# Final expert weights (high half of w3, all of w2) loaded one expert at a time, paced by the last two attention batches, with the matching waits on the tensor engine

A Trainium2 kernel in raw Bass, reviewed for correctness before it was run.

## The reference

~~~python
import numpy as np
import jax
import jax.numpy as jnp
def _softmax(x, axis=-1):
    return jax.nn.softmax(x, axis=axis)
def _gelu(x):
    return jax.nn.gelu(x, approximate=True)
def _silu(x):
    return jax.nn.silu(x)
def _sigmoid(x):
    return jax.nn.sigmoid(x)
def _layernorm(x, axis=-1, eps=1e-05):
    m = jnp.mean(x, axis=axis, keepdims=True)
    v = jnp.var(x, axis=axis, keepdims=True)
    return (x - m) / jnp.sqrt(v + eps)
def _scatter_add(tgt, idx, src, axis=0):
    return tgt.at[idx].add(src)
def _segment_sum(src, seg, n):
    return jax.ops.segment_sum(src, seg, n)
kernel_name = 'mk_flamingo_gated_d1_seqx_r4_3b7e6b'
def setup_inputs(seed: int=0):
    np.random.seed(seed)
    _w = jnp.asarray
    def _rec_inputs():
        import jax
        import jax.numpy as jnp
        _rk = jax.random.key(seed)
        x = 7.22e-05 + 1 * jax.random.normal(jax.random.fold_in(_rk, 1), (32, 112, 256), jnp.float32)
        _lenS = 112 - jax.random.randint(jax.random.fold_in(_rk, 7), (32,), 0, max(1, 112 // 4) + 1, jnp.int32)
        _lenS2 = 375 - jax.random.randint(jax.random.fold_in(_rk, 8), (32,), 0, max(1, 375 // 4) + 1, jnp.int32)
        _ctx_1024P = jax.random.normal(jax.random.fold_in(_rk, 11), (32, 16, 256), jnp.float32)
        _ctx_1024c = jax.random.dirichlet(jax.random.fold_in(_rk, 511), 0.3 * jnp.ones((16,), jnp.float32), (32, 375))
        _ctx_1024t = jnp.einsum('bsk,bkd->bsd', _ctx_1024c, _ctx_1024P)
        _ctx_1024t = _ctx_1024t * jax.lax.rsqrt(jnp.mean(jnp.square(_ctx_1024t)) + 1e-12) * 0.953939
        ctx_1024 = 4.13588e-05 + 0.999923 * (_ctx_1024t + 0.3 * jax.random.normal(jax.random.fold_in(_rk, 611), (32, 375, 256), jnp.float32))
        _g = jax.random.normal(jax.random.fold_in(_rk, 9001), (2, 1), jnp.float32)
        _g = jnp.sign(_g) * jnp.maximum(jnp.abs(_g), 1.0) + (_g == 0) * 1.0
        g_xattn = _g[0]
        g_ffn = _g[1]
        return (x, ctx_1024, g_xattn, g_ffn)
    x, ctx_1024, g_xattn, g_ffn = _rec_inputs()
    def _L0_xattn_setup():
        import jax, jax.numpy as jnp
        import numpy as np
        EMB = 256
        HEADS = 16
        HEAD_DIM = EMB // HEADS
        key = jax.random.key(seed)
        ks = jax.random.split(key, 11)
        B, S = (4, 512)
        scale = 1.0 / np.sqrt(EMB)
        inp = {'query': jax.random.normal(ks[0], (B, S, EMB), jnp.float32), 'key': jax.random.normal(ks[1], (B, S, EMB), jnp.float32), 'value': jax.random.normal(ks[2], (B, S, EMB), jnp.float32), 'Wq': jax.random.normal(ks[3], (EMB, EMB), jnp.float32) * scale, 'bq': jnp.zeros((EMB,), jnp.float32), 'Wk': jax.random.normal(ks[4], (EMB, EMB), jnp.float32) * scale, 'bk': jnp.zeros((EMB,), jnp.float32), 'Wv': jax.random.normal(ks[5], (EMB, EMB), jnp.float32) * scale, 'bv': jnp.zeros((EMB,), jnp.float32), 'Wo': jax.random.normal(ks[6], (EMB, EMB), jnp.float32) * scale, 'bo': jnp.zeros((EMB,), jnp.float32)}
        return inp
    _L0_xattn_all = _L0_xattn_setup()
    _L0_xattn_in = {k: v for k, v in _L0_xattn_all.items() if k in ('Wq', 'bq', 'Wk', 'bk', 'Wv', 'bv', 'Wo', 'bo')}
    del _L0_xattn_all
    def _L0_ffn_setup():
        import jax, jax.numpy as jnp
        import numpy as np
        B, S, D = (4, 512, 256)
        E, K = (8, 2)
        H = 352
        key = jax.random.key(seed)
        kx, kr, k1, k2, k3 = jax.random.split(key, 5)
        s = 0.02
        return {'x': jax.random.normal(kx, (B, S, D), dtype=jnp.float32), 'w_router': jax.random.normal(kr, (E, D), dtype=jnp.float32) * s, 'w1': jax.random.normal(k1, (E, D, H), dtype=jnp.float32) * s, 'w2': jax.random.normal(k2, (E, H, D), dtype=jnp.float32) * s, 'w3': jax.random.normal(k3, (E, D, H), dtype=jnp.float32) * s}
    _L0_ffn_all = _L0_ffn_setup()
    _L0_ffn_in = {k: v for k, v in _L0_ffn_all.items() if k in ('w_router', 'w1', 'w2', 'w3')}
    del _L0_ffn_all
    return {'x': x, 'ctx_1024': ctx_1024, 'g_xattn': g_xattn, 'g_ffn': g_ffn, 'L0_xattn_Wq': _L0_xattn_in['Wq'], 'L0_xattn_bq': _L0_xattn_in['bq'], 'L0_xattn_Wk': _L0_xattn_in['Wk'], 'L0_xattn_bk': _L0_xattn_in['bk'], 'L0_xattn_Wv': _L0_xattn_in['Wv'], 'L0_xattn_bv': _L0_xattn_in['bv'], 'L0_xattn_Wo': _L0_xattn_in['Wo'], 'L0_xattn_bo': _L0_xattn_in['bo'], 'L0_ffn_w_router': _L0_ffn_in['w_router'], 'L0_ffn_w1': _L0_ffn_in['w1'], 'L0_ffn_w2': _L0_ffn_in['w2'], 'L0_ffn_w3': _L0_ffn_in['w3']}
def reference(x, ctx_1024, g_xattn, g_ffn, L0_xattn_Wq, L0_xattn_bq, L0_xattn_Wk, L0_xattn_bk, L0_xattn_Wv, L0_xattn_bv, L0_xattn_Wo, L0_xattn_bo, L0_ffn_w_router, L0_ffn_w1, L0_ffn_w2, L0_ffn_w3):
    import jax
    import jax.numpy as jnp
    def _L0_xattn_ref(query, key, value, Wq, bq, Wk, bk, Wv, bv, Wo, bo):
        import jax, jax.numpy as jnp
        import numpy as np
        EMB = 256
        HEADS = 16
        HEAD_DIM = EMB // HEADS
        B, S, E = query.shape
        H, D = (HEADS, HEAD_DIM)
        def split_heads(x):
            return x.reshape(B, -1, H, D).transpose(0, 2, 1, 3)
        Q = split_heads(query @ Wq + bq)
        K = split_heads(key @ Wk + bk)
        V = split_heads(value @ Wv + bv)
        scores = jnp.einsum('bhqd,bhkd->bhqk', Q, K) / jnp.sqrt(jnp.float32(D))
        attn = jax.nn.softmax(scores, axis=-1)
        out = jnp.einsum('bhqk,bhkd->bhqd', attn, V)
        out = out.transpose(0, 2, 1, 3).reshape(B, S, E)
        return out @ Wo + bo
    def _L0_ffn_ref(x, w_router, w1, w2, w3):
        import jax, jax.numpy as jnp
        import numpy as np
        B, S, D = (4, 512, 256)
        E, K = (8, 2)
        H = 352
        bsz, seqlen, dim = x.shape
        xf = x.reshape(-1, dim)
        scores = jax.nn.softmax(xf @ w_router.T, axis=-1)
        expert_weights, expert_indices = jax.lax.top_k(scores, K)
        h = jax.nn.silu(jnp.einsum('td,edh->eth', xf, w1)) * jnp.einsum('td,edh->eth', xf, w3)
        y = jnp.einsum('eth,ehd->etd', h, w2)
        y_t = jnp.swapaxes(y, 0, 1)
        sel = jnp.take_along_axis(y_t, expert_indices[:, :, None], axis=1)
        out = jnp.sum(expert_weights[:, :, None] * sel, axis=1)
        return out.reshape(bsz, seqlen, dim)
    x = x + jnp.tanh(g_xattn[0]) * _L0_xattn_ref(_layernorm(x, axis=-1), ctx_1024, ctx_1024, L0_xattn_Wq, L0_xattn_bq, L0_xattn_Wk, L0_xattn_bk, L0_xattn_Wv, L0_xattn_bv, L0_xattn_Wo, L0_xattn_bo)
    x = x + jnp.tanh(g_ffn[0]) * _L0_ffn_ref(_layernorm(x, axis=-1), L0_ffn_w_router, L0_ffn_w1, L0_ffn_w2, L0_ffn_w3)
    return x
_drawn_inputs = setup_inputs
def setup_inputs(seed=0):
    import zlib
    import numpy as np
    out = dict(_drawn_inputs(seed))
    spreads = {'L0_xattn_bq': (0.0, 0.488),
     'L0_xattn_bk': (0.0, 0.8),
     'L0_xattn_bv': (0.0, 0.1),
     'L0_xattn_bo': (0.0, 0.1)}
    factors = {'L0_ffn_w_router': 8.0, 'L0_ffn_w1': 8.0, 'L0_ffn_w2': 8.0, 'L0_ffn_w3': 8.0}
    for name, (base, spread) in spreads.items():
        noise = np.random.default_rng([zlib.crc32(name.encode()), seed]).standard_normal(out[name].shape)
        drawn = base * np.exp(spread * noise) if base else spread * noise
        out[name] = jnp.asarray(drawn.astype(out[name].dtype))
    for name, factor in factors.items():
        out[name] = (out[name] * factor).astype(out[name].dtype)
    return out
~~~

## The kernel before

This version passed the check below.

Parts that the change does not touch are left out, as marked.

~~~python
import concourse.bass as bass
from concourse import mybir
from concourse.alu_op_type import AluOpType as ALU
from contextlib import ExitStack
def flamingo(nc, x, ctx_kv, g_xattn, g_ffn, Wq, bq, Wk, bk, Wv, bv, Wo, bo, w_router, w1, w2, w3, out):
    f32, f32r, i32, bf16 = mybir.dt.float32, mybir.dt.float32r, mybir.dt.int32, mybir.dt.bfloat16
    ACT, AX = mybir.ActivationFunctionType, mybir.AxisListType
    B, SQ, EMB = x.shape
    SK = ctx_kv.shape[2]
    HEADS, HD = 16, EMB // 16
    KC = 3
    KW = SK // KC
    P = 128
    DC = EMB // P
    PAIRS = HEADS // 2
    SKP = SK + 1
    QW = 2 * SQ
    KQ = SKP + QW
    LN_EPS = 1e-5
    ONE_ROW = 96
    NSLOT = 3
    NX = 16
    GB = 4
    NG = B // GB
    NE, _, F = w1.shape
    TOK = B * SQ
    TOP = 2
    FC = (F + P - 1) // P
    TILES = TOP * TOK // P + NE - 1
    PER_E = TOK // P
    ROWS = (NE * PER_E + NE) * P
    EARLY, SNAP = 28, 4
    TW = 64
    NS = 3
    NXG, NY = 6, 4
    NI, NIS, GATE = 16, 8, 19
    xn_dram = nc.dram_tensor("xn_scratch", (TOK + P, EMB), f32, kind="Internal").ap()
    table = nc.dram_tensor("slot_table", (ROWS, 2), i32, kind="Internal").ap()
    ctx = ExitStack()
    late = ExitStack()
    with ctx, late:
        def sb(name, shape, dt=f32):
            return ctx.enter_context(nc.sbuf_tensor(name, shape, dt))
        def sem(name):
            return ctx.enter_context(nc.semaphore(name))
# ... lines 46 to 61 left out
        KLO, QHI, KHI, QLO = 0, SKP, KQ, KQ + SKP
# ... lines 63 to 65 left out
        NP = 14
# ... lines 67 to 96 left out
        split = late.enter_context(nc.sbuf_tensor("split", [P, 2, DC, 2 * KQ], f32r))
        stack = late.enter_context(nc.sbuf_tensor("stack", [ONE_ROW + 1, NSLOT, PAIRS, KQ], f32r))
        late.close()
        w2_sb, w3_hi = sb("w2_sb", [P, FC, NE, EMB]), sb("w3_hi", [P, NE, F])
        xg, xg_t = sb("xg", [P, NXG, EMB]), sb("xg_t", [P, NS, DC, P])
        silu, h, h_t = sb("silu", [P, F]), sb("h", [P, FC * P]), sb("h_t", [P, FC, P])
        y = sb("y", [P, NY, EMB])
        ps = ctx.enter_context(nc.psum_tensor("ps", [P, 8, 512], f32))
        WARM = 56
        MAXB, EXPB, PVB, BA, BB_, BC = 0, 2, 4, 5, 6, 7
        XTB, AB, BB, HTB, YB = 0, 1, 2, 3, 4
# ... lines 108 to 110 left out
        s_ctx = [sem(f"s_ctx{n}") for n in range(NSLOT)]
        s_stack = [sem(f"s_stack{n}") for n in range(NSLOT)]
        s_stack_gp = sem("s_stack_gp")
        s_nmrow = [[sem(f"s_nmrow{h}{n}") for n in range(NSLOT)] for h in range(2)]
        s_msk, s_tanh, s_bog, s_link = sem("s_msk"), sem("s_tanh"), sem("s_bog"), sem("s_link")
        s_half1, s_ln1, s_rs1, s_rstd1 = (sem(n) for n in ("s_half1", "s_ln1", "s_rs1", "s_rstd1"))
# ... lines 117 to 119 left out
        s_split0, s_one, s_vpad = sem("s_split0"), sem("s_one"), sem("s_vpad")
        s_met_sp, s_met_gp = sem("s_met_sp"), sem("s_met_gp")
        s_xn, s_xn_ps, s_xn_t, s_xb = sem("s_xn"), sem("s_xn_ps"), sem("s_xn_t"), sem("s_xb")
        s_k_ps, s_khi, s_klo = sem("s_k_ps"), sem("s_khi"), sem("s_klo")
        s_q_ps, s_q_raw, s_qhi, s_qlo = (sem(n) for n in ("s_q_ps", "s_q_raw", "s_qhi", "s_qlo"))
        s_v_ps, s_v = sem("s_v_ps"), sem("s_v")
        s_max_ps, s_max, s_nm_ps, s_nm_t = (sem(n) for n in ("s_max_ps", "s_max", "s_nm_ps", "s_nm_t"))
        s_exp_ps, s_exp, s_pv, s_pv_t = (sem(n) for n in ("s_exp_ps", "s_exp", "s_pv", "s_pv_t"))
        s_ot_ps, s_rsum, s_o_nat, s_on_ps, s_o_t = (sem(n) for n in ("s_ot_ps", "s_rsum", "s_o_nat", "s_on_ps", "s_o_t"))
        s_o_ps, s_x2, s_st2 = sem("s_o_ps"), sem("s_x2"), sem("s_st2")
# ... lines 130 to 139 left out
        s_tot, s_map = sem("s_tot"), sem("s_map")
        s_w13, s_w2 = sem("s_w13"), sem("s_w2")
        s_idx_in = [sem(f"s_idx_in{n}") for n in range(NIS)]
        s_xg = [sem(f"s_xg{n}") for n in range(NXG)]
# ... lines 144 to 146 left out
        FIRST, LAST = -3, B
        MAX_IN = (0, 1, 2, 3, 5, 7, 9, 10)
        MAP_AT = [(GB * SNAP + n, k) for n, k in ((8, 2), (9, 1), (9, 2), (9, 5), (9, 8), (10, 2), (11, 2), (12, 1), (12, 2), (12, 8), (13, 1), (13, 2))]
        SPARE = 32 * DC + 16 * (B - GB * (SNAP + 1))
        LG, RK, CT = 384, 400, 440
        UNITS = [list(range(n, n + GB)) for n in range(0, B, GB)]
        NU = len(UNITS)
        def routed_in(i):
            if i == B - 1:
                return NU - 2
            return (i - 6) // GB if i >= 6 and (i - 6) % GB == 0 and (i - 6) // GB < NU - 2 else None
        def settled_in(i):
            return (i - 7) // GB if i >= 7 and (i - 7) % GB == 0 and (i - 7) // GB < NU - 2 else None
        def placed_before(u):
            return TOP * sum(len(UNITS[n]) for n in range(u % 2, u, 2))
        def placed(n, g):
            return 16 * TOP * sum(len(UNITS[u]) for u in range(g, n, 2))
        def wait(eng, s, v):
            if v > 0:
                eng.wait_ge(s, v)
        def place_of(n):
            return (n - B) % NSLOT
        def max_banks(c, t):
            if c == 0 and t % 2:
                return EXPB, EXPB + 1
            return (BB_, BC) if c == B - 1 and t in (3, 5) else (MAXB, MAXB + 1)
        def stacked(n):
            return 256 * (n // NSLOT + 1) - (96 if n % NSLOT == 0 else 0)
        def live(n):
            return n if 0 <= n < B else None
        def xrow(n):
            return xa[:, n % NX, :]
        def bc_e(ap):
            return ap.rearrange("p (b o) -> p b o", o=1).broadcast_to([SQ, GB, NE])
        def bc_b(ap):
            return ap.rearrange("p (o e) -> p o e", o=1).broadcast_to([SQ, GB, NE])
        block = ctx.enter_context(nc.Block())
        @block.sync
        def _(sp):
            def load_ctx(b):
                wait(sp, s_v_ps, KC * (b - NSLOT + 1))
                sp.dma_start(ctx_t[:, b % NSLOT, :, :], ctx_kv[b, :, :].rearrange("(c p) s -> p c s", p=P)).then_inc(s_ctx[b % NSLOT], 16)
            def load_x(g):
                if g >= 4:
                    wait(sp, s_xn2, GB * (g - 3))
                    for n in range(GB):
                        wait(sp, s_x2st[n], 16 * (g - 3))
                sp.dma_start(xa[:, GB * g % NX:GB * g % NX + GB, :], x[GB * g:GB * g + GB, :, :].rearrange("b q d -> q b d")).then_inc(s_x[g % 4], 16)
            load_x(0)
            sp.dma_start(wq_sb[:, :, :], Wq.rearrange("(k p) n -> p k n", p=P)).then_inc(s_wq, 16)
            load_ctx(0)
            sp.dma_start(wk_sb[:, :, :], Wk.rearrange("(k p) n -> p k n", p=P)).then_inc(s_wk, 16)
            sp.dma_start(bq_sb[:, :], bq.rearrange("(k p) -> p k", p=P), allow_slow_non_contiguous=True).then_inc(s_wq, 16)
            sp.dma_start(bk_sb[:, :], bk.rearrange("(k p) -> p k", p=P), allow_slow_non_contiguous=True).then_inc(s_wk, 16)
            sp.dma_start(wv_sb[:, :, :], Wv.rearrange("(k p) n -> p k n", p=P)).then_inc(s_wv, 16)
            load_ctx(1)
            load_ctx(2)
            def store_x2(b):
                wait(sp, s_st2, b + 1)
                sp.dma_start(out[SQ * b:SQ * b + SQ, :], xrow(b)).then_inc(s_x2st[b % GB], 16)
            def store_xn2(r):
                if r == GB * (SNAP + 1):
                    sp.wait_ge(s_spare, SPARE)
                sp.wait_ge(s_xn2 if r < B - 1 else s_xn2_end, min(r + 1, B - 1) if r < B - 1 else 1)
                sp.dma_start(xn_dram[SQ * r:SQ * r + SQ, :], xn2[:, r % GB, :]).then_inc(s_xn2st[r % GB], 16)
            def load_idx(t):
                at = sp.value_load(s_idx[0:1, t:t + 1], min_val=0, max_val=ROWS // P - 1)
                wait(sp, s_idx_in[t % NIS], 16 * (t // NIS))
                sp.dma_start(idx[:, t % NI, :], table.rearrange("(t p) c -> t p c", p=P)[bass.ds(at, 1), :, :].rearrange("t p c -> p (t c)")
                             ).then_inc(s_idx_in[t % NIS], 16)
            def load_w2(c):
                n = min(P, F - P * c)
                sp.dma_start(w2_sb[0:n, c, :, :], w2[:, P * c:P * c + n, :].rearrange("e p d -> p e d")).then_inc(s_w2, 16)
            for i in range(FIRST, LAST + 1):
                s, a = live(i + 2), live(i + 3)
                if i == LAST - 2:
                    sp.wait_ge(s_map, 1)
                    for g in range(2):
                        sp.wait_ge(s_scat[g], placed(SNAP + 1, g))
                    sp.sem_inc(s_met_sp, 1)
                    for t in range(NIS):
                        load_idx(t)
                if i == LAST - 1:
                    sp.wait_ge(s_exp_ps, 12 * (B - 2))
                    sp.sem_inc(s_met_sp, 1)
                    sp.wait_ge(s_stack[(B - 1) % NSLOT], stacked(B - 1))
                    sp.wait_ge(s_nmrow[0][(B - 1) % NSLOT], 32 * ((B - 1) // NSLOT + 1))
                    sp.dma_start(w3_hi[:, :, :], w3[:, P:2 * P, :].rearrange("e p f -> p e f")).then_inc(s_w13, 16)
                    load_w2(0)
                if s is not None:
                    if s < 2:
                        sp.wait_ge(s_split0, 1)
                    wait(sp, s_exp_ps, 12 * (s - NSLOT + 1))
                    src, dst = split[:, s % 2, :, :].bitcast(f32), stack[:, place_of(s), :, :].bitcast(f32)
                    def from_high(g):
                        rows, pr = slice(32 * g, 32 * g + 32), slice(DC * g, DC * g + DC)
                        sp.dma_start(dst[0:32, pr, 0:SKP], src[rows, :, KHI:KHI + SKP]).then_inc(s_stack[s % NSLOT], 16)
                        sp.dma_start(dst[0:32, pr, SKP:KQ], src[rows, :, QHI:QHI + QW]).then_inc(s_stack[s % NSLOT], 16)
                    def from_low(g):
                        rows, pr = slice(32 * g, 32 * g + 32), slice(DC * g, DC * g + DC)
                        sp.dma_start(dst[32:64, pr, :], src[rows, :, KLO:KLO + KQ]).then_inc(s_stack[s % NSLOT], 16)
                        sp.dma_start(dst[64:96, pr, :], src[rows, :, KHI:KHI + KQ]).then_inc(s_stack[s % NSLOT], 16)
                    if s == 0:
                        sp.wait_ge(s_qlo, 1)
                        sp.wait_ge(s_khi, DC)
                        for g in range(3):
                            from_high(g)
                        sp.wait_ge(s_klo, DC)
                        for g in range(2):
                            from_low(g)
                    else:
                        wait(sp, s_klo, DC * (s + 1))
                        sp.sem_inc(s_met_sp, 1)
                        wait(sp, s_qlo, s + 1)
                        for g in range(4):
                            from_high(g)
                            from_low(g)
                if a is not None and NSLOT - 1 <= a < B - 1:
                    load_ctx(a + 1)
                if live(i - 2) is not None:
                    store_x2(i - 2)
                if live(i - 3) is not None:
                    store_xn2(i - 3)
                if i == -1:
                    load_x(2)
                if i == 2:
                    load_x(3)
                if i == 1:
                    sp.wait_ge(s_pad, 2)
                    sp.dma_start(table.rearrange("(p n) c -> p (n c)", n=256), pad_tab[:, :, :, :].rearrange("p a b c -> p (a b c)")).then_inc(s_tab0, 16)
                    for n in range(DC):
                        sp.dma_start(out[TOK:TOK + P, P * n:P * n + P], ident[:, :]).then_inc(s_spare, 16)
                        sp.dma_start(xn_dram[TOK:TOK + P, P * n:P * n + P], ident[:, :]).then_inc(s_spare, 16)
                if 1 <= i <= B - GB * (SNAP + 1):
                    n = GB * (SNAP + 1) + i - 1
                    sp.dma_start(xn_dram[SQ * n:SQ * n + SQ, :], x[n, :, :]).then_inc(s_spare, 16)
                if i == 3:
                    sp.wait_ge(s_tab0, 16)
                if 3 <= i < 15:
                    e2 = (i - 3) % 4 * 2
                    src, dst, k = ((w1, w1_sb[:, 0], 0), (w1, w1_sb[:, 1], 1), (w3, w3_lo, 0))[(i - 3) // 4]
                    sp.dma_start(dst[:, e2:e2 + 2, :], src[e2:e2 + 2, P * k:P * k + P, :].rearrange("e p f -> p e f")).then_inc(s_w13, 16)
                if i >= 8 and i % GB == 0 and i // GB + 2 < NG:
                    load_x(i // GB + 2)
                if i == LAST - 1:
                    sp.wait_ge(s_nmrow[1][(B - 1) % NSLOT], 32 * ((B - 1) // NSLOT + 1))
                    for c in range(1, FC):
                        load_w2(c)
                    for t in range(NIS, NI):
                        load_idx(t)
            store_xn2(B - 2)
            store_x2(B - 1)
            store_xn2(B - 1)
            for t in range(TILES):
                sp.wait_ge(s_add[t % NIS], 16 * (t // NIS + 1))
                sp.sem_inc(s_done, 1)
                if t + NI < EARLY:
                    load_idx(t + NI)
                if t == GATE:
                    sp.wait_ge(s_map, 2)
                    for g in range(2):
                        sp.wait_ge(s_scat[g], placed(NU, g))
                    sp.sem_inc(s_met_sp, 1)
                    for n in range(EARLY, NI + GATE - 3):
                        load_idx(n)
                elif t > GATE and t + NI - 4 < TILES:
                    load_idx(t + NI - 4)
        @block.gpsimd
        def _(gp):
            gp.memset(ident[:, :], 0.0).then_inc(s_ident, 1)
            gp.memset(head_rows[:, :], 1.0).then_inc(s_heads, 1)
            gp.wait_ge(s_ident, 1)
            gp.affine_select(out=ident[:, :], in_=ident[:, :], compare_op=ALU.not_equal, fill=1.0, base=0,
                             pattern=[[-1, P]], channel_multiplier=1).then_inc(s_ident, 1)
            gp.wait_ge(s_heads, 1)
            gp.affine_select(out=head_rows[:, :], in_=head_rows[:, :], compare_op=ALU.is_ge, fill=0.0, base=0,
                             pattern=[[-HD, 8]], channel_multiplier=1).then_inc(s_heads, 1)
            gp.wait_ge(s_heads, 2)
            gp.affine_select(out=head_rows[:, :], in_=head_rows[:, :], compare_op=ALU.is_ge, fill=0.0, base=HD - 1,
                             pattern=[[HD, 8]], channel_multiplier=-1).then_inc(s_heads, 1)
            for m in (KLO, KHI):
                last = gp.memset(split[:, :, :, m + SK:m + SKP].bitcast(f32), 0.0)
            last.then_inc(s_split0, 1)
            gp.wait_ge(s_split0, 1)
            for n in range(NSLOT):
                gp.memset(stack[ONE_ROW:ONE_ROW + 1, n, :, 0:SKP].bitcast(f32), 1.0).then_inc(s_one, 1)
            gp.wait_ge(s_one, NSLOT)
            gp.memset(v_sb[:, :, :, :, HD:HD + 1], 1.0).then_inc(s_vpad, 1)
            gp.wait_ge(s_vpad, 1)
            gp.wait_ge(s_msk, 1)
            def nm_rows(c, half):
                wait(gp, s_nm_t, 2 * c + half + 1)
                wait(gp, s_exp_ps, 12 * (c - NSLOT + 1))
                gp.sem_inc(s_met_gp, 1)
                dst = stack[ONE_ROW:ONE_ROW + 1, place_of(c), 4 * half:4 * half + 4, :].bitcast(f32)
                for h in range(2):
                    gp.dma_start(dst[:, :, SKP + SQ * h:SKP + SQ * h + SQ],
                                 negmax_t[4 * h:4 * h + 4, half, :].bitcast(f32)).then_inc(s_nmrow[half][c % NSLOT], 16)
            def stack_first():
                src, dst = split[:, 0, :, :].bitcast(f32), stack[:, place_of(0), :, :].bitcast(f32)
                gp.wait_ge(s_qlo, 1)
                gp.wait_ge(s_khi, DC)
                rows, pr = slice(96, 128), slice(3 * DC, 4 * DC)
                gp.dma_start(dst[0:32, pr, 0:SKP], src[rows, :, KHI:KHI + SKP]).then_inc(s_stack_gp, 16)
                gp.dma_start(dst[0:32, pr, SKP:KQ], src[rows, :, QHI:QHI + QW]).then_inc(s_stack_gp, 16)
                gp.dma_start(dst[64:96, pr, :], src[rows, :, KHI:KHI + KQ]).then_inc(s_stack_gp, 16)
                gp.wait_ge(s_klo, DC)
                gp.dma_start(dst[32:64, pr, :], src[rows, :, KLO:KLO + KQ]).then_inc(s_stack_gp, 16)
                rows, pr = slice(64, 96), slice(2 * DC, 3 * DC)
                gp.dma_start(dst[32:64, pr, :], src[rows, :, KLO:KLO + KQ]).then_inc(s_stack_gp, 16)
                gp.dma_start(dst[64:96, pr, :], src[rows, :, KHI:KHI + KQ]).then_inc(s_stack_gp, 16)
            def place(u, j, k):
                gp.wait_ge(s_slots, u + 1)
                gp.sem_inc(s_met_gp, 1)
                gp.indirect_dma_start(table, bass.IndirectOffsetOnAxis(ap=slots_i[:, u % 2, GB * k + j:GB * k + j + 1], axis=0),
                                      pay[:, UNITS[u][j], k, :], None).then_inc(s_scat[u % 2], 16)
            def queries(a):
# ... lines 364 to 367 left out
                if a >= 2:
                    gp.sem_inc(s_met_gp, 1)
                    gp.wait_ge(s_stack[(a - 2) % NSLOT], stacked(a - 2))
                for h in range(2):
                    mask = q_mask[:, h:h + 1].broadcast_to([P, DC * SQ]).rearrange("p (k q) -> p k q", k=DC)
# ... lines 373 to 378 left out
            def step(i):
# ... lines 380 to 384 left out
                if r is not None:
                    gp.wait_ge(s_rstd2, r + 1)
                    wait(gp, s_xn2_ps, r - GB + 1)
                    gp.sem_inc(s_met_gp, 1)
                    wait(gp, s_xn2st[r % GB], 16 * (r // GB))
                    gp.tensor_scalar(xn2[:, r % GB, :], xrow(r), mv2[:, r % 2, 0:1], rstd2[:, r % 2:r % 2 + 1], ALU.subtract, ALU.mult).then_inc(s_xn2, 1)
                if i == B - 1:
                    gp.wait_ge(s_exp_ps, 12 * (B - 1))
                    gp.memset(h_end, 0.0).then_inc(s_hpad, 1)
                    stored(GB * (SNAP + 1))
# ... lines 395 to 414 left out
                if u is not None:
                    gp.wait_ge(s_exp_ps, 12 * b + 9)
                    gp.sem_inc(s_met_gp, 1)
                    place(u, j, 1)
                if i == FIRST:
# ... lines 420 to 425 left out
                if i == 1:
# ... lines 427 to 430 left out
                    gp.affine_select(out=before[:, :], in_=before[:, :], compare_op=ALU.is_gt, fill=0.0, base=0,
                                     pattern=[[1, SQ]], channel_multiplier=-1).then_inc(s_shape, 1)
            h_end = h[:, F:FC * P]
            def stored(n_batches):
                for n in range(GB):
                    gp.wait_ge(s_xn2st[n], 16 * (n_batches // GB))
                    gp.wait_ge(s_x2st[n], 16 * (n_batches // GB))
                gp.sem_inc(s_met_gp, 1)
            def gather(t):
                gp.wait_ge(s_idx_in[t % NIS], 16 * (t // NIS + 1))
                wait(gp, s_xg_ps, t - NXG + 1)
                gp.sem_inc(s_met_gp, 1)
                gp.indirect_dma_start(xg[:, t % NXG, :], None, xn_dram, bass.IndirectOffsetOnAxis(ap=idx[:, t % NI, 0:1], axis=0)
                                      ).then_inc(s_xg[t % NXG], 16)
            def add(t):
# ... lines 446 to 448 left out
                gp.wait_ge(s_y, t + 1)
                gp.sem_inc(s_met_gp, 1)
                gp.indirect_dma_start(out, bass.IndirectOffsetOnAxis(ap=idx[:, t % NI, 0:1], axis=0), y[:, t % NY, :], None,
                                      compute_op=ALU.add).then_inc(s_add[t % NIS], 16)
            AHEAD = 4
            for i in range(FIRST, LAST):
                step(i)
            step(LAST)
            for t in range(0, TILES + 1):
                if t + AHEAD == EARLY:
# ... lines 459 to 468 left out
        def _(act):
# ... lines 470 to 508 left out
            def step(i):
# ... lines 510 to 512 left out
                for k in range(12):
# ... lines 514 to 519 left out
                    if b is not None:
                        n, reader = 12 * b + k, 12 * b + k - NP
                        act.wait_ge(s_exp_ps, n + 1)
                        if reader >= 0:
                            act.wait_ge(s_pv, reader // 3 + 1)
# ... lines 525 to 541 left out
                    if k in ((7, 9) if i == FIRST else (4, 9)) and a is not None:
                        m = k // 9
                        act.wait_ge(s_k_ps, DC * a + m + 1)
                        if a >= 2:
                            act.wait_ge(s_stack[(a - 2) % NSLOT], stacked(a - 2))
                        act.activation(split[:, a % 2, m, KHI:KHI + SK], ps[:, BB_ if m else BC, 0:SK], ACT.Identity, bias=bk_sb[:, m:m + 1]).then_inc(s_khi, 1)
                    if k == 6 and c is not None:
# ... lines 549 to 572 left out
            def negmax_out(c, half, bank):
                act.wait_ge(s_nm_ps, 2 * c + half + 1)
                if c > 0:
                    act.wait_ge(s_nmrow[half][(c - 1) % NSLOT], 32 * ((c - 1) // NSLOT + 1))
                act.activation(negmax_t[:, half, :], ps[0:8, bank, 0:SQ], ACT.Copy).then_inc(s_nm_t, 1)
            def third_batch():
# ... lines 579 to 585 left out
                last.then_inc(s_q_raw, 1)
                act.wait_ge(s_stack[0], stacked(0))
                act.wait_ge(s_stack_gp, 96)
                for m in range(DC):
                    act.wait_ge(s_k_ps, 2 * DC + m + 1)
                    act.activation(split[:, 0, m, KHI:KHI + SK], ps[:, BB_ if m else BC, 0:SK], ACT.Identity, bias=bk_sb[:, m:m + 1]).then_inc(s_khi, 1)
            for i in range(FIRST, LAST):
                step(i)
                if i == -2:
# ... lines 595 to 611 left out
            for t in range(TILES + 1):
# ... lines 613 to 618 left out
                if t > 0:
                    act.wait_ge(s_h_ps, t)
                    wait(act, s_y_ps, t - 1)
                    act.activation(h_t[:, :, :], ps[:, HTB, 0:FC * P], ACT.Copy).then_inc(s_h_t, 1)
                if t == 3:
                    norm_turned(B - 1)
# ... lines 625 to 637 left out
        def _(dve):
# ... lines 639 to 668 left out
            def route(u, part):
                n = len(UNITS[u])
                first, nn = UNITS[u][0], n * NE
                lgu, eq, lg2 = lg[:, u % 2, 0:n, :], r_eq[:, 0:n, :], r_lg2[:, 0:n, :]
                top, top2, col, inv = r_max[:, 0:n], r_max2[:, 0:n], r_col[:, 0:n], r_inv[:, 0:n]
# ... lines 674 to 717 left out
                if part == 7:
                    gate = pay[:, first:first + n, :, 1].bitcast(f32)
                    link(dve.tensor_scalar(gate[:, :, 0], inv, tanh_g[:, 1:2], None, ALU.mult))
                    link(dve.scalar_tensor_tensor(out=gate[:, :, 1], in0=exp2, scalar=tanh_g[:, 1:2], in1=inv, op0=ALU.mult, op1=ALU.mult))
# ... lines 722 to 879 left out
            def early_map(part):
# ... lines 881 to 887 left out
                if part == 3:
                    link(dve.tensor_scalar(taken_c[:, :], ct_b[:, :], float(EARLY), None, ALU.min))
                    dve.memset(taken[:, NE:NE + 1], 0.0)
                if part == 4:
# ... lines 892 to 912 left out
            def late_map(part):
# ... lines 914 to 930 left out
                if part == 2:
# ... lines 932 to 936 left out
                    link(dve.scalar_tensor_tensor(out=s_tile[:, 0:rest], in0=w_pad[:, 0:rest], scalar=pad_at[:, :], in1=s_tile[:, 0:rest], op0=ALU.mult, op1=ALU.add))
                    link(dve.scalar_tensor_tensor(out=w_tile[:, 0:rest], in0=w_tile[:, 0:rest], scalar=n_pad[:, :], in1=tile_no[:, 0:rest], op0=ALU.add, op1=ALU.min))
                    link(dve.tensor_scalar(w_tile[:, 0:rest], w_tile[:, 0:rest], float(EARLY), None, ALU.add))
                    dve.tensor_copy(e_idx[:, EARLY:TILES], e_tile[:, 0:rest])
# ... lines 941 to 967 left out
            def take_logits(r):
                dve.wait_ge(s_lg_ps, r + 1)
                dve.tensor_copy(lg[:, r // GB % 2, r % GB, :], ps[0:SQ, BB_, LG:LG + NE]).then_inc(s_lg, 1)
            for i in range(FIRST, LAST):
                step(i)
            polish2(B - 2)
# ... lines 974 to 1012 left out
        def _(pe):
# ... lines 1014 to 1016 left out
            def exps(b, k):
# ... lines 1018 to 1022 left out
                if k % 6 == 0:
                    pe.wait_ge(s_nmrow[k // 6][b % NSLOT], 32 * (b // NSLOT + 1))
                wait(pe, s_exp, 12 * b + k - 1)
                for m in range(2):
                    p = 2 * g + m
                    last = pe.matmul(ps[0:KW, EXPB + k % 2, QW * m:QW * m + QW],
                                     stack[:, place_of(b), p, KW * ch:KW * ch + KW], stack[:, place_of(b), p, SKP:KQ], start=True, stop=True)
                last.then_inc(s_exp_ps, 1)
            def values(b, g):
                pe.wait_ge(s_exp, 12 * b + 3 * g + 3)
# ... lines 1033 to 1044 left out
            def maxes(c, t):
                if t == 0:
                    pe.wait_ge(s_stack[c % NSLOT], stacked(c))
                if t == 0 and c == 0:
                    pe.wait_ge(s_stack_gp, 96)
# ... lines 1050 to 1242 left out
                            pe.wait_ge(s_cum, SNAP + 1)
                            pe.matmul(ps[0:1, BB_, CT:CT + NE], ones[:, 0:1], cum[:, SNAP % 2, :], start=True, stop=True).then_inc(s_tot, 1)
            def turn_rows(t):
                pe.wait_ge(s_xg[t % NXG], 16 * (t // NXG + 1))
                wait(pe, s_xg_t, t)
                for k in range(DC):
                    last = pe.transpose(ps[:, XTB, P * k:P * k + P], xg[:, t % NXG, P * k:P * k + P], ident[:, :])
                last.then_inc(s_xg_ps, 1)
            def third_batch():
                pe.wait_ge(s_klo, 2 * DC)
                pe.wait_ge(s_xn, 3)
                for m in range(DC):
                    last = pe.transpose(ps[:, BB_, P + SQ * m:P + SQ * m + SQ], xn[:, P * m:P * m + P], ident[0:SQ, 0:SQ])
                last.then_inc(s_xn_ps, 1)
                pe.wait_ge(s_v, KC)
                pe.wait_ge(s_ctx[2], 16)
                key_proj(2, 0, BC)
                pe.wait_ge(s_xn_t, 3)
                for m in range(DC):
                    for n in range(DC):
                        last = pe.matmul(ps[:, BB_, SQ * m:SQ * m + SQ], wq_sb[:, n, P * m:P * m + P], xn_t[:, n, :],
                                         start=(n == 0), stop=(n == DC - 1))
                last.then_inc(s_q_ps, 1)
                pe.wait_ge(s_q_raw, 3)
                key_proj(2, 1, BB_)
            for i in range(FIRST, LAST):
                step(i)
                if i == -2:
                    third_batch()
                if i == -1:
                    negmax_turn(0, 1, PVB)
            def attention_out(e):
                pe.wait_ge(s_x2, e)
                pe.wait_ge(s_pv_t, e + 1)
                for g in range(4):
                    last = pe.transpose(ps[0:SQ, BA, P * g:P * g + P], pv_t[:, g, :], ident[:, :])
                last.then_inc(s_ot_ps, 1)
            def out_turned(e):
                pe.wait_ge(s_o_nat, e + 1)
                for m in range(DC):
                    last = pe.transpose(ps[:, BA, SQ * m:SQ * m + SQ], o_nat[:, P * m:P * m + P], ident[0:SQ, 0:SQ])
                last.then_inc(s_on_ps, 1)
            def out_proj(e):
                pe.wait_ge(s_o_t, e + 1)
                for n in range(DC):
                    last = pe.matmul(ps[0:SQ, BA, 0:EMB], o_t[:, n, :], wo_sb[:, n, :], start=(n == 0), stop=(n == DC - 1))
                last.then_inc(s_o_ps, 1)
            def total():
                pe.wait_ge(s_cum, NU)
                pe.matmul(ps[0:1, BC, 0:NE], ones[:, 0:1], cum[:, (NU - 1) % 2, :], start=True, stop=True).then_inc(s_tot, 1)
            pe.wait_ge(s_map, 1)
            pe.wait_ge(s_hpad, 1)
            def inner(t, w, bank, e, s):
                for k in range(DC):
                    last = pe.matmul(ps[:, bank, 0:F], xg_t[:, t % NS, k, :], w[k][:, bass.ds(e, 1), :].rearrange("p e f -> p (e f)"),
                                     start=(k == 0), stop=(k == DC - 1))
                last.then_inc(s, 1)
            e_m = None
            for t in range(TILES + 1):
                o, m, x1 = t - 1, t, t + 1
                e_o = e_m
                if m < TILES:
                    e_m = pe.value_load(e_idx[0:1, m:m + 1], min_val=0, max_val=NE - 1)
                    if m == 0:
                        pe.wait_ge(s_w13, 208)
                    pe.wait_ge(s_xg_t, m + 1)
                    wait(pe, s_silu, m)
                    inner(m, (w1_sb[:, 0], w1_sb[:, 1]), AB, e_m, s_a)
                if o >= 0:
                    pe.wait_ge(s_h, o + 1)
                    wait(pe, s_h_t, o)
                    for c in range(FC):
                        last = pe.transpose(ps[:, HTB, P * c:P * c + P], h[:, P * c:P * c + P], ident[:, :])
                    last.then_inc(s_h_ps, 1)
                if t == 2:
                    out_proj(B - 1)
                if t == 3:
                    pe.wait_ge(s_xn2_t, B - 1)
                    pe.wait_ge(s_xn2_end, 1)
                    turn2(B - 1, BC)
                if t == 5:
                    pe.wait_ge(s_x2, B)
                    ranks(NU - 1, BA)
                    total()
                if x1 < TILES:
                    turn_rows(x1)
                if t == 0:
                    for g in range(4):
                        values(B - 1, g)
                    pe.wait_ge(s_exp, 12 * B)
                if m < TILES:
                    wait(pe, s_h, m)
                    inner(m, (w3_lo, w3_hi), BB, e_m, s_b)
                if t == 0:
                    pe.wait_ge(s_xn2_t, B - 2)
                    pe.wait_ge(s_xn2, B - 1)
                    turn2(B - 2, BC)
                    attention_out(B - 1)
                if t == 1:
                    out_turned(B - 1)
                    pe.wait_ge(s_slot, NU - 1)
                    pe.wait_ge(s_lg, B - 2)
                    logits(B - 2, BB_, LG)
                if t == 3:
                    pe.wait_ge(s_lg, B - 1)
                    logits(B - 1, BB_, LG)
                if o >= 0:
                    if o == 0:
                        pe.wait_ge(s_w2, 16 * FC)
                        pe.wait_ge(s_pv_t, B)
                    pe.wait_ge(s_h_t, o + 1)
                    wait(pe, s_y, o)
                    for c in range(FC):
                        n = min(P, F - P * c)
                        last = pe.matmul(ps[:, YB, 0:EMB], h_t[0:n, c, :], w2_sb[0:n, c, bass.ds(e_o, 1), :].rearrange("p e d -> p (e d)"),
                                         start=(c == 0), stop=(c == FC - 1))
                    last.then_inc(s_y_ps, 1)
_INS = ['x', 'ctx_1024', 'g_xattn', 'g_ffn', 'L0_xattn_Wq', 'L0_xattn_bq', 'L0_xattn_Wk', 'L0_xattn_bk', 'L0_xattn_Wv',
        'L0_xattn_bv', 'L0_xattn_Wo', 'L0_xattn_bo', 'L0_ffn_w_router', 'L0_ffn_w1', 'L0_ffn_w2', 'L0_ffn_w3']
def kernel(**inputs):
    import numpy as np
    import concourse.bacc as bacc
    from concourse.bass_utils import run_bass_kernel_spmd
    nc = bacc.Bacc("TRN2", target_bir_lowering=False, num_devices=1)
    arrays, args = {}, []
    for name in _INS:
        a = inputs[name]
        if name == 'ctx_1024':
            a = np.transpose(a, (0, 2, 1))
        a = np.ascontiguousarray(a)
        arrays[f"in_{name}_dram"] = a
        args.append(nc.dram_tensor(f"in_{name}_dram", a.shape, mybir.dt.from_np(a.dtype), kind="ExternalInput").ap())
    b, q, d = inputs['x'].shape
    args.append(nc.dram_tensor("out_0_dram", (b * q + 128, d), mybir.dt.float32, kind="ExternalOutput").ap())
    flamingo(nc, *args)
    r = run_bass_kernel_spmd(nc, [arrays], core_ids=[0])
    return r.results[0]["out_0_dram"][0:b * q, :].reshape(b, q, d)
~~~

## The change

The last weight loads, `w3_hi` and `w2_sb`, land in memory that `split` and `stack` used during attention. Instead of four large transfers late in the loop, `last_weights` issues 32 per-expert transfers. Each is held back by a rising `s_exp_ps` value, so they trickle in while batches B-2 and B-1 go through their exponentials. This should leave the DMA queues free for small latency-bound transfers and have the weights ready when the expert phase starts. The tensor engine's waits on `s_w13` and `s_w2` are restated for the new number of transfers.

~~~diff
--- before.py
+++ after.py
@@ -213,11 +213,17 @@
                 at = sp.value_load(s_idx[0:1, t:t + 1], min_val=0, max_val=ROWS // P - 1)
                 wait(sp, s_idx_in[t % NIS], 16 * (t // NIS))
                 sp.dma_start(idx[:, t % NI, :], table.rearrange("(t p) c -> t p c", p=P)[bass.ds(at, 1), :, :].rearrange("t p c -> p (t c)")
                              ).then_inc(s_idx_in[t % NIS], 16)
-            def load_w2(c):
-                n = min(P, F - P * c)
-                sp.dma_start(w2_sb[0:n, c, :, :], w2[:, P * c:P * c + n, :].rearrange("e p d -> p e d")).then_inc(s_w2, 16)
+            def last_weights(first, end):
+                for n in range(first, end):
+                    sp.wait_ge(s_exp_ps, 12 * (B - 2) + 2 * n // 3 + 1)
+                    e, c = n % NE, n // NE - 1
+                    if c < 0:
+                        sp.dma_start(w3_hi[:, e, :], w3[e, P:2 * P, :]).then_inc(s_w13, 16)
+                    else:
+                        m = min(P, F - P * c)
+                        sp.dma_start(w2_sb[0:m, c, e, :], w2[e, P * c:P * c + m, :]).then_inc(s_w2, 16)
             for i in range(FIRST, LAST + 1):
                 s, a = live(i + 2), live(i + 3)
                 if i == LAST - 2:
                     sp.wait_ge(s_map, 1)
@@ -225,15 +231,8 @@
                         sp.wait_ge(s_scat[g], placed(SNAP + 1, g))
                     sp.sem_inc(s_met_sp, 1)
                     for t in range(NIS):
                         load_idx(t)
-                if i == LAST - 1:
-                    sp.wait_ge(s_exp_ps, 12 * (B - 2))
-                    sp.sem_inc(s_met_sp, 1)
-                    sp.wait_ge(s_stack[(B - 1) % NSLOT], stacked(B - 1))
-                    sp.wait_ge(s_nmrow[0][(B - 1) % NSLOT], 32 * ((B - 1) // NSLOT + 1))
-                    sp.dma_start(w3_hi[:, :, :], w3[:, P:2 * P, :].rearrange("e p f -> p e f")).then_inc(s_w13, 16)
-                    load_w2(0)
                 if s is not None:
                     if s < 2:
                         sp.wait_ge(s_split0, 1)
                     wait(sp, s_exp_ps, 12 * (s - NSLOT + 1))
@@ -287,12 +286,13 @@
                     src, dst, k = ((w1, w1_sb[:, 0], 0), (w1, w1_sb[:, 1], 1), (w3, w3_lo, 0))[(i - 3) // 4]
                     sp.dma_start(dst[:, e2:e2 + 2, :], src[e2:e2 + 2, P * k:P * k + P, :].rearrange("e p f -> p e f")).then_inc(s_w13, 16)
                 if i >= 8 and i % GB == 0 and i // GB + 2 < NG:
                     load_x(i // GB + 2)
+                if i == LAST - 2:
+                    sp.wait_ge(s_stack[(B - 1) % NSLOT], stacked(B - 1))
+                    last_weights(0, 2 * NE)
                 if i == LAST - 1:
-                    sp.wait_ge(s_nmrow[1][(B - 1) % NSLOT], 32 * ((B - 1) // NSLOT + 1))
-                    for c in range(1, FC):
-                        load_w2(c)
+                    last_weights(2 * NE, (FC + 1) * NE)
                     for t in range(NIS, NI):
                         load_idx(t)
             store_xn2(B - 2)
             store_x2(B - 1)
@@ -1303,9 +1303,9 @@
                 e_o = e_m
                 if m < TILES:
                     e_m = pe.value_load(e_idx[0:1, m:m + 1], min_val=0, max_val=NE - 1)
                     if m == 0:
-                        pe.wait_ge(s_w13, 208)
+                        pe.wait_ge(s_w13, 16 * 4 * NE)
                     pe.wait_ge(s_xg_t, m + 1)
                     wait(pe, s_silu, m)
                     inner(m, (w1_sb[:, 0], w1_sb[:, 1]), AB, e_m, s_a)
                 if o >= 0:
@@ -1347,9 +1347,9 @@
                     pe.wait_ge(s_lg, B - 1)
                     logits(B - 1, BB_, LG)
                 if o >= 0:
                     if o == 0:
-                        pe.wait_ge(s_w2, 16 * FC)
+                        pe.wait_ge(s_w2, 16 * FC * NE)
                         pe.wait_ge(s_pv_t, B)
                     pe.wait_ge(s_h_t, o + 1)
                     wait(pe, s_y, o)
                     for c in range(FC):
~~~

## The check

The check is the build for the chip, then a run in the instruction-level simulator with its race detector on. The run must end, and the outputs must be finite and agree with the reference within bounds. The ways it can end:

A. it passes
B. a data race: two accesses to the same memory (SBUF, PSUM or DRAM) that nothing orders, a PSUM bank conflict among them
C. a semaphore race: a wait that different increments can meet, or an increment or clear that is not ordered with a wait and can change what the wait sees
D. deadlock or hang: instructions wait on each other for ever, whether the build finds the cycle, the simulator stops, or the run times out
E. NaN or inf turns up in an output or on the way
F. wrong values: finite, but they differ from the reference by more than the check allows
G. a read of memory that was never written or still holds another tile's data, or an access out of bounds
H. the build refuses the kernel: no space, an operand or instruction that the hardware rules do not allow, or a check of the builder such as low-precision accumulation
I. the chip stops the program with an error

## The review, before the run

**Overlay of `w2_sb` and `w3_hi` on `split` and `stack`.** With KQ = 376 + 224 = 600, `split` takes 19200 bytes per partition and each of the three `stack` places takes 19200. If allocation restarts at the same base after `late.close()`, `w2_sb` covers bytes 0 to 24576 and `w3_hi` covers 24576 to 35840. Together they touch `split` and place 0 only.

- `place_of` gives batch 29 place 0, batch 30 place 1 and batch 31 place 2.
- Place 0 is last read by the exps of batch 29. The smallest new wait is `12 * (B - 2) + 1` = 361, which is past all of them.
- The last readers of `split` are the stack DMAs of batches 30 and 31. Batch 31 is covered by `sp.wait_ge(s_stack[(B - 1) % NSLOT], stacked(B - 1))`. Batch 30 is covered through the tensor engine, which waits for that stack in `maxes` before its exps.
- The dropped `s_nmrow` waits concern batch 31, whose rows go to place 2. The new tiles do not reach it, so no race is seen here.

**Progress of SP.** At i = 30 the waits rise to 360 + 30//3 + 1 = 371. At i = 31 they rise to 360 + 62//3 + 1 = 381. Both lie inside the 384 exps issued by the step loop.

- `store_x2(28)`, `store_xn2(27)` and the first eight `load_idx` calls are issued before SP blocks at i = 30.
- The `xn2` slot waits on gpsimd need the store of r-4, so at most the store of batch 27. That store is already issued.
- No cycle is seen in this part.
- The removed `sem_inc(s_met_sp, 1)` has no visible waiter.

**Shapes.** `w3[e, P:2 * P, :]` is 128 by 352 and matches `w3_hi[:, e, :]`. For c = 2, m = 96, which matches `w2_sb[0:m, c, e, :]`. Indices n = 0..7 give `w3_hi`, and n = 8..31 give c = 0..2 over all eight experts. Every expert and chunk is loaded once.

**Count of `s_w2`.** FC * NE = 24 transfers of 16 make 384. The wait is `16 * FC * NE` = 384, which matches.

**Count of `s_w13`.** This semaphore collects two groups of loads.

- The early group is untouched: `if 3 <= i < 15:` issues one transfer per trip, each with `dst[:, e2:e2 + 2, :]`, so two experts per DMA. That is 12 transfers and 12 * 16 = 192.
- The old late group was a single `w3_hi` transfer worth 16. The old total was 208, exactly the old wait `pe.wait_ge(s_w13, 208)`, which confirms that the early group gives 192.
- The new late group is eight transfers worth 128. The new total is 192 + 128 = 320.
- The new wait is `pe.wait_ge(s_w13, 16 * 4 * NE)` = 16 * 32 = 512.

The formula counts four weight pieces (`w1_sb[:, 0]`, `w1_sb[:, 1]`, `w3_lo`, `w3_hi`) at one transfer per expert. Three of those pieces still travel in pairs of experts, so they give four increments each rather than eight. The semaphore stops at 320, and 192 of the awaited increments never come. The whole SP block is visible and contains every load of these four tiles.

**Consequence.** The wait stands at `m == 0` in the expert loop, before the first `inner`. The tensor engine stops there after the attention steps. It never issues the `s_a` increment, `values(B - 1, g)`, `turn2(B - 2, BC)` or any `s_y_ps`. The other engines then block on its semaphores: SP blocks in its tail on the remaining stores or `s_add`, and gpsimd blocks on `s_y`. Nothing later can raise `s_w13`, so the run cannot end. No earlier fault was found that would be reported first.

**Numerics.** The arithmetic is untouched; only transfer grouping and timing change.

The place that deserves the least trust is `pe.wait_ge(s_w13, 16 * 4 * NE)`.

Chances: A 1%, B 2%, C 1%, D 94%, E 0.5%, F 0.5%, G 0.5%, H 0.5%, I 0%.

Forecast: D

## The result

The version deadlocked.

~~~text
DeadlockException: Deadlock detected!
simulate(): machine quiescent with 6 timeline(s) still parked — deadlock:
  core 0 I-1236: parked on SemWait { wait: SyncWait { sync_type: semaphore, id: 176, ant_name: Some("s_st2"), wait_mode: sem_ge_imm, wait_value: Some(32), wait_reg: None }, receive_overhead_ns: 0 }
  core 0 I-15878: parked on SemWait { wait: SyncWait { sync_type: semaphore, id: 210, ant_name: Some("s_w13"), wait_mode: sem_ge_imm, wait_value: Some(512), wait_reg: None }, receive_overhead_ns: 12 }
  core 0 I-3311: parked on SemWait { wait: SyncWait { sync_type: semaphore, id: 199, ant_name: Some("s_slots"), wait_mode: sem_ge_imm, wait_value: Some(7), wait_reg: None }, receive_overhead_ns: 8 }
  core 0 I-7099: parked on SemWait { wait: SyncWait { sync_type: semaphore, id: 238, ant_name: Some("f_a"), wait_mode: sem_ge_imm, wait_value: Some(1), wait_reg: None }, receive_overhead_ns: 8 }
  core 0 I-7101: parked on DeviceAcquire { device: Engine { engine: Activation, component: WAIT_STAGE }, role: OTHER, parts: DeviceParts { mask: 65535, mode: 0 } }
  core 0 I-9742: parked on SemWait { wait: SyncWait { sync_type: semaphore, id: 240, ant_name: Some("f_silu"), wait_mode: sem_ge_imm, wait_value: Some(1), wait_reg: None }, receive_overhead_ns: 11 }
  Core 0: PE is stuck at I-15878 (EventSemaphore, just before kernel.py:1297): s_w13 (Sem210) is 320 and must be >= 512. Everything found on this core that adds to it has run; SP I-1056 (DMACopy, kernel.py:222) is the last in program order.
  Core 0: PL is stuck at I-3311 (EventSemaphore, just before kernel.py:361): s_slots (Sem199) is 6 and must be >= 7. DVE I-9765 (TensorCopy, kernel.py:730) would add 1, but comes 14 instructions after I-9742, where DVE is stuck; 1 more instruction would add to it.
  Core 0: DVE is stuck at I-9742 (EventSemaphore, just before kernel.py:981): f_silu (Sem240) is 0 and must be >= 1. ACT I-7099 (Activation, kernel.py:616) would add 1, but ACT is stuck at it; 62 more instructions would add to it.
  Core 0: ACT is stuck at I-7099 (Activation, kernel.py:616): f_a (Sem238) is 0 and must be >= 1. PE I-15892 (Matmult, kernel.py:1297) would add 1, but comes 4 instructions after I-15878, where PE is stuck; 62 more instructions would add to it.
  Core 0: SP is stuck at I-1236 (DMACopy, kernel.py:206): s_st2 (Sem176) is 31 and must be >= 32. DVE I-9777 (BNStats, kernel.py:957) would add 1, but comes 21 instructions after I-9742, where DVE is stuck.
~~~

## The repair

A later version passed the same check. Against the failing version:

~~~diff
--- before.py
+++ after.py
@@ -270,27 +270,25 @@
                     load_x(2)
                 if i == 2:
                     load_x(3)
                 if i == 1:
                     sp.wait_ge(s_pad, 2)
                     sp.dma_start(table.rearrange("(p n) c -> p (n c)", n=256), pad_tab[:, :, :, :].rearrange("p a b c -> p (a b c)")).then_inc(s_tab0, 16)
                     for n in range(DC):
                         sp.dma_start(out[TOK:TOK + P, P * n:P * n + P], ident[:, :]).then_inc(s_spare, 16)
                         sp.dma_start(xn_dram[TOK:TOK + P, P * n:P * n + P], ident[:, :]).then_inc(s_spare, 16)
-                if 1 <= i <= B - GB * (SNAP + 1):
-                    n = GB * (SNAP + 1) + i - 1
+                for n in range(GB * (SNAP + 1) + 2 * i - 2, GB * (SNAP + 1) + 2 * i) if 1 <= i <= (B - GB * (SNAP + 1)) // 2 else ():
                     sp.dma_start(xn_dram[SQ * n:SQ * n + SQ, :], x[n, :, :]).then_inc(s_spare, 16)
                 if i == 3:
                     sp.wait_ge(s_tab0, 16)
-                if 3 <= i < 15:
-                    e2 = (i - 3) % 4 * 2
-                    src, dst, k = ((w1, w1_sb[:, 0], 0), (w1, w1_sb[:, 1], 1), (w3, w3_lo, 0))[(i - 3) // 4]
-                    sp.dma_start(dst[:, e2:e2 + 2, :], src[e2:e2 + 2, P * k:P * k + P, :].rearrange("e p f -> p e f")).then_inc(s_w13, 16)
+                for n in (2 * i - 6, 2 * i - 5) if 3 <= i < 8 else (i + 2,) if 8 <= i < 22 else ():
+                    src, dst, h = ((w1, w1_sb[:, 0], 0), (w1, w1_sb[:, 1], 1), (w3, w3_lo, 0))[n // NE]
+                    sp.dma_start(dst[:, n % NE, :], src[n % NE, P * h:P * h + P, :]).then_inc(s_w13, 16)
                 if i >= 8 and i % GB == 0 and i // GB + 2 < NG:
                     load_x(i // GB + 2)
                 if i == LAST - 2:
                     sp.wait_ge(s_stack[(B - 1) % NSLOT], stacked(B - 1))
                     last_weights(0, 2 * NE)
                 if i == LAST - 1:
                     last_weights(2 * NE, (FC + 1) * NE)
                     for t in range(NIS, NI):
                         load_idx(t)
~~~

## Which parts matter

Each of these was run through the same check:

- only the part of the repair at lines 279 to 280 (from `if 1 <= i <= B - GB * (SNAP + 1):`) of the failing version: deadlocked, as before
- only the part of the repair at lines 284 to 287 (from `if 3 <= i < 15:`) of the failing version: passed the check

## Why

The fault is a count mismatch on `s_w13`. The change rewrote the wait to `pe.wait_ge(s_w13, 16 * 4 * NE)`, which is 16 * 32 = 512. That figure assumes all four pieces, `w1_sb[:, 0]`, `w1_sb[:, 1]`, `w3_lo` and `w3_hi`, arrive in one transfer per expert.

Of these four, only `w3_hi` was regrouped that way. Its eight transfers in `last_weights` add 8 * 16 = 128. The other three pieces still come from the untouched block `if 3 <= i < 15:`, which issues one transfer per trip with `dst[:, e2:e2 + 2, :]`. That is 12 transfers and 12 * 16 = 192.

The total is 320, which is the value the tool prints: "s_w13 (Sem210) is 320 and must be >= 512". Before the change the same early block plus one `w3_hi` transfer gave 208, which was the old wait.

On SP, every load that adds to `s_w13` stands in the trip loop, before the tail that starts with `store_xn2(B - 2)`. The tool says all of them have run. The last is the `w3_hi` transfer at kernel.py:222. So the wait on PE has no holder, because nothing left in the program could raise the semaphore.

The other engines are stuck as a consequence:

- On PE, the wait stands just before the matmul of the first `inner`, which would be the first to raise `f_a`. PE never gets there.
- ACT waits for `f_a` >= 1 and is stuck at the instruction that would raise `f_silu`.
- DVE waits for `f_silu` >= 1. It stands 14 instructions before the add to `s_slots` and 21 before the add to `s_st2`.
- Pool waits in `place` for `s_slots` >= 7.
- SP, in `store_x2(B - 1)`, waits for `s_st2` >= 32.

"62 more instructions would add to it" on `f_a` fits TILES = 56 + 7 = 63, with none of the 63 done.

The repair of lines 284 to 287 is a cure. The new loop issues n = 0 to 9 over trips 3 to 7, two per trip, and n = 10 to 23 over trips 8 to 21, one per trip. That is 24 transfers and 384. With 128 from `w3_hi` the semaphore reaches exactly 512, so the wait is met only when every transfer has landed. Run alone, this part passed the check.

The part at lines 279 to 280 only repaces the spare copies into `xn_dram`, still 12 in number. It leaves `s_w13` untouched, and alone it deadlocked as before.

A smaller repair would leave the early loads in pairs and lower the wait to `16 * (12 + NE)`, which is 320 (not run). The evidence does not settle which of the two is faster.

## On a chip

It would hang on a chip as well: the code issues 20 transfers worth 16 each on `s_w13`, so a wait for 512 can never be met. The Trainium skill's "Debugging Trainium Hangs" names unsatisfiable semaphore waits as a cause of kernel hangs, and the run would end in an execution timeout. No chip run is shown.

## The review in hindsight

The review was right, and the step that decided it was adding up both producer groups of `s_w13` separately. It multiplied out the untouched block (12 transfers, 192), checked that against the old wait of 208, added the new 128 and set 320 against 512. Those are the two numbers the tool printed. It also confirmed that the whole SP block is visible, so no load hidden on SP could fill the gap.

The aftermath was partly wrong. The review has the other engines block on the tensor engine's semaphores, while the tool shows this directly for ACT alone, on `f_a`; the rest are parked further down the chain. The review also says "gpsimd blocks on `s_y`", while the tool found Pool parked earlier, in `place`, on `s_slots` >= 7. The wait `gp.wait_ge(s_slots, u + 1)` in `place` was visible, but the steps that lead from PE to the missing increment are in parts left out. This does not affect the cause or the letter.

The overlay argument rested on the assumption that allocation restarts at the same base. The pass with only lines 284 to 287 repaired, with the race detector on, raised no objection to the late loads.

## What to carry to other kernels

When transfers are split or merged, recount every producer of the semaphore, including loops outside the edited region, and compare the sum with each wait. A formula such as pieces times experts assumes that every piece is issued at that granularity. The old pair of total and wait gives a quick check: here 192 + 16 = 208 fixed the share of the untouched loop.
